# A change to a kernel

A Trainium2 kernel in raw Bass. Each change is traced through the code before it is run; then its result is given, and at the end why.

## The inputs

From the reference program:

~~~python
kernel_name = 'mk_gnn_preln_d1_gnn_r32_729cb2'
~~~

The reference program's inputs, by name, type and shape:

~~~text
x: float32 [3125, 160]
src: int32 [50000]
dst: int32 [50000]
edge_attr_4: float32 [50000, 4]
node_vec1: float32 [3125, 1]
L0_gnn_wm000: float32 [64, 1, 64]
L0_gnn_wm011: float32 [64, 1, 32]
L0_gnn_wm101: float32 [32, 1, 32]
L0_gnn_wm110: float32 [32, 1, 64]
L0_gnn_lm0: float32 [64, 64]
L0_gnn_lm1: float32 [32, 32]
L0_gnn_wu000: float32 [64, 64, 64]
L0_gnn_wu011: float32 [64, 32, 32]
L0_gnn_wu101: float32 [32, 64, 32]
L0_gnn_wu110: float32 [32, 32, 64]
L0_gnn_lu0: float32 [64, 64]
L0_gnn_lu1: float32 [32, 32]
~~~

## The kernel

This version passes the check below. Parts that the changes do not touch are left out, as marked.

~~~python
from contextlib import ExitStack
import numpy as np
import concourse.bass as bass
from concourse import mybir
def gnn_layer(nc, x, src, dst, edge_attr, wm000, wm011, wm101, wm110, lm0, lm1,
              wu000, wu011, wu101, wu110, lu0, lu1, out):
    f32, i32 = mybir.dt.float32, mybir.dt.int32
    ALU, ACT, AX = mybir.AluOpType, mybir.ActivationFunctionType, mybir.AxisListType
    N, D = x.shape
    E = src.shape[0]
    M0, M1 = lm0.shape[0], lm1.shape[0]
    V = 3 * M1
    P = 128
    NB = 25
    B = N // NB
    assert B * NB == N and B <= P and M0 + V == D
    EC = -(-E // P)
    TAIL = E - (P - 1) * EC
    assert 0 < TAIL <= EC
    SC = 17
    NSC = EC // SC
    assert NSC * SC == EC
    REC = 6
    GT = 2
    GE = GT * P
    NG = (E - NB) // GE + NB
    NSLOT = 8
    NPART = 4
    AHEAD = 3
    NT = NG * GT
    DUMP = P * NT
    NPAD = P * EC - E
    GH, GD, GR, GV = 0, D, 2 * D, 2 * D + 3 * M0
    GW = GV + M1
    HALF = GW // 2
    NCH = -(-GW // P)
    GREST = GW - (NCH - 1) * P
    MAGIC = 12582912.0
    FAN_M = M0 + M1
# ... lines 40 to 44 left out
    NC = C0 + C1
    TQ = 4
    HC = 16
    VA = M0 - 2 * HC
    NTC = NC - HC
    NQ = NTC // TQ
    assert 2 * M0 == P and NQ * TQ == NTC and VA % (2 * TQ) == 0
    h_dram = nc.dram_tensor("h_dram", (N, D), f32, kind="Internal").ap()
    t011_dram = nc.dram_tensor("t011_dram", (NB, B, M1 * M1), f32, kind="Internal").ap()
    h0t_dram = nc.dram_tensor("h0t_dram", (NB, M0, B), f32, kind="Internal").ap()
    rec_dram = nc.dram_tensor("rec_dram", (P * NT + NPAD, REC), f32, kind="Internal").ap()
    ctx = ExitStack()
    with ctx:
        def sb(name, shape, dt=f32):
            return ctx.enter_context(nc.sbuf_tensor(name, shape, dt))
        def sem(name):
            return ctx.enter_context(nc.semaphore(name))
        hx_sb = sb("hx_sb", [B, NB, D])
        G = sb("G", [P, NB, 2, HALF])
# ... lines 64 to 77 left out
        EARLY = 3 * SC
        HB = (NB + 1) // 2
        assert (NB + 1) * EARLY <= HB * EC
        ZB = -(-NT * REC // GW)
        early = ExitStack()
        def eb(name, shape, dt=f32):
            return early.enter_context(nc.sbuf_tensor(name, shape, dt))
# ... lines 85 to 109 left out
        big = early.enter_context(nc.sbuf_tensor("one_hot_blocks", [P, NB + 1, EC], f32))
        scan = early.enter_context(nc.sbuf_tensor("running_places", [P, HB, EC], f32))
        tst = scan[0:B, :, :].rearrange("p b t -> p (b t)")[:, 0:M1 * M1]
        cps_bank = early.enter_context(nc.psum_tensor("count_prefix", [P, 512], f32))
        cps = cps_bank[:, 0:2 * (NB + 1)].rearrange("p (i b) -> p i b", i=2)
        psH = early.enter_context(nc.psum_tensor("psH", [P, 512], f32))
        psL = early.enter_context(nc.psum_tensor("psL", [P, 512], f32))
        psT0 = early.enter_context(nc.psum_tensor("psT0", [P, 2, 512], f32))
        with early, nc.Block() as block:
            @block.sync
            def _(sp):
                sp.wait_ge(s["edge_memset"], 3)
                for tile, dram in ((src_i, src), (dst_i, dst)):
                    sp.dma_start(tile[0:P - 1, :], dram[0:(P - 1) * EC].rearrange("(p t) -> p t", t=EC)
                                 ).then_inc(s["edges_loaded"], 16)
                    sp.dma_start(tile[P - 1:P, 0:TAIL], dram[(P - 1) * EC:E].rearrange("(p t) -> p t", p=1)
                                 ).then_inc(s["edges_loaded"], 16)
                sp.dma_start(ea[0:P - 1, :, :], edge_attr[0:(P - 1) * EC, :].rearrange("(p t) c -> p t c", t=EC)
                             ).then_inc(s["attrs_loaded"], 16)
                sp.dma_start(ea[P - 1:P, 0:TAIL, :], edge_attr[(P - 1) * EC:E, :].rearrange("(p t) c -> p t c", p=1)
                             ).then_inc(s["attrs_loaded"], 16)
                sp.dma_start(hx_sb[:, :, :], x.rearrange("(b p) f -> p b f", p=B)).then_inc(s["nodes_loaded"], 16)
                sp.wait_ge(s["consts_made"], 1)
                sp.dma_start(rec_dram[0:P * NT, :].rearrange("(p t) c -> p (t c)", p=P),
                             G[:, 0:ZB, :, :].rearrange("p b i f -> p (b i f)")[:, 0:NT * REC]
                             ).then_inc(s["zero_sent"], 16)
                sp.wait_ge(s["weights_zeroed"], 2)
                wl = s["weights_loaded"]
                def rows(r0, n, c0, w):
                    done = 0
                    while done < n:
                        c, p = divmod(r0 + done, P)
                        m = min(n - done, P - p)
                        sp.dma_start(Wm[p:p + m, c, c0:c0 + w.shape[1]], w[done:done + m, :]).then_inc(wl, 16)
                        done += m
                        loads.append(1)
                rows(GH, M0, 0, lm0)
                rows(GD, M0, 0, wm000[:, 0, :])
                rows(GV, M1, 0, wm110[:, 0, :])
                for k in range(3):
                    rows(GH + M0 + k * M1, M1, M0 + k * M1, lm1)
                    rows(GD + M0 + k * M1, M1, M0 + k * M1, wm101[:, 0, :])
                    rows(GR + k * M0, M0, M0 + k * M1, wm011[:, 0, :])
                    sp.dma_start(L1[k * M1:(k + 1) * M1, k * M1:(k + 1) * M1], lu1).then_inc(wl, 16)
                sp.dma_start(L0[:, :], lu0).then_inc(wl, 16)
                for i in range(2):
                    sp.dma_start(W0[i * M0:(i + 1) * M0, 0:HC, :],
                                 wu000[i * HC:(i + 1) * HC].rearrange("u v w -> v u w")).then_inc(wl, 16)
                sp.dma_start(W0[:, HC:C0, :],
                             wu000[2 * HC:M0].rearrange("u v w -> (u v) w").rearrange("(c p) w -> p c w", p=P)
                             ).then_inc(wl, 16)
                sp.dma_start(W0[:, C0:NC, :], wu110.rearrange("u v w -> (u v) w").rearrange("(c p) w -> p c w", p=P)
                             ).then_inc(wl, 16)
                sp.dma_start(W011[:, :, :], wu011).then_inc(wl, 16)
                sp.dma_start(W101[:, :, :], wu101.rearrange("u v w -> v u w")).then_inc(wl, 16)
                n_weights.append(len(loads) + 3 + 7)
                sp.wait_ge(s["h_ready"], 2)
                sp.dma_start(h_dram.rearrange("(b p) f -> p b f", p=B), h_sb[:, :, :]).then_inc(s["h_stored"], 16)
                sp.sem_inc(hp["h0T_stored"], 16)
                sp.sem_inc(hp["T011_stored"], 16)
                with sp.Fori(0, NB) as b:
                    sp.wait_ge(hp["h_copied"], 2 * b + 2)
                    sp.dma_start(h0t_dram[bass.ds(b, 1), :, :].rearrange("b p f -> p b f"), h0T[:, None, :]
                                 ).then_inc(hp["h0T_stored"], 16)
                    sp.wait_ge(hp["T011_staged"], b + 2)
                    sp.dma_start(t011_dram[bass.ds(b, 1), :, :].rearrange("b p f -> p b f"), tst[:, None, :]
                                 ).then_inc(hp["T011_stored"], 16)
                sp.wait_ge(s["h_stored"], 16)
                sp.wait_ge(hp["T011_stored"], 16 * NB + 16)
                sp.wait_ge(hp["h0T_stored"], 16 * NB + 16)
            @block.gpsimd
            def _(pool):
                pool.memset(src_i[96:P, TAIL:EC], N).then_inc(s["edge_memset"], 1)
                pool.memset(dst_i[96:P, TAIL:EC], 0).then_inc(s["edge_memset"], 1)
                pool.memset(ea[96:P, TAIL:EC, :], 0.0).then_inc(s["edge_memset"], 1)
                pool.wait_ge(s["edge_memset"], 3)
                pool.memset(G[:, 0:ZB, :, :], 0.0).then_inc(s["consts_made"], 1)
                pool.memset(ones[:, :], 1.0).then_inc(s["consts_made"], 1)
                pool.memset(lower[:, :], 0.0).then_inc(s["consts_made"], 1)
                pool.memset(ident[:, :], 0.0).then_inc(s["consts_made"], 1)
                pool.wait_ge(s["consts_made"], 4)
                pool.affine_select(out=lower[:, :], in_=lower[:, :], compare_op=ALU.is_ge, fill=1.0,
                                   base=0, pattern=[[-1, P]], channel_multiplier=1).then_inc(s["consts_made"], 1)
                pool.affine_select(out=ident[:, :], in_=ident[:, :], compare_op=ALU.not_equal, fill=1.0,
                                   base=0, pattern=[[-1, P]], channel_multiplier=1).then_inc(s["consts_made"], 1)
                pool.iota(gidx[:, :], pattern=[[1, NG]], base=0, channel_multiplier=0,
                          allow_small_or_imprecise_dtypes=True).then_inc(s["consts_made"], 1)
                pool.wait_ge(s["consts_made"], 7)
                pool.memset(Wm[:, :, :], 0.0).then_inc(s["weights_zeroed"], 1)
                pool.memset(L1[:, :], 0.0).then_inc(s["weights_zeroed"], 1)
                pool.memset(G[:, ZB:NB, :, :], 0.0).then_inc(s["G_zeroed"], 1)
                pool.wait_ge(s["zero_sent"], 16)
                def step(t, slot):
                    pool.wait_ge(s[f"staged{slot}"], 4 * (t // 2 + 1))
                    for j in range(SC):
                        pool.indirect_dma_start(rec_dram, bass.IndirectOffsetOnAxis(ap=stage_row[:, slot, j:j + 1], axis=0),
                                                stage[:, slot, j, :], None).then_inc(s[f"scattered{slot}"], 16)
                with pool.Fori(0, NSC // 2) as i:
                    for slot in range(2):
                        pool.wait_ge(s[f"staged{slot}"], 4 * i + 4)
                        pool.sem_inc(s["scatters_begun"], 1)
                        for j in range(SC):
                            pool.indirect_dma_start(
                                rec_dram, bass.IndirectOffsetOnAxis(ap=stage_row[:, slot, j:j + 1], axis=0),
                                stage[:, slot, j, :], None).then_inc(s[f"scattered{slot}"], 16)
                for t in range(NSC // 2 * 2, NSC):
                    step(t, t % 2)
                pool.wait_ge(s["scattered0"], 16 * SC * ((NSC + 1) // 2))
                pool.wait_ge(s["scattered1"], 16 * SC * (NSC // 2))
            @block.scalar
            def _(act):
                act.wait_ge(s["attrs_loaded"], 32)
                act.wait_ge(s["edges_loaded"], 64)
                act.wait_ge(s["rows_ready"], 1)
                def step(c0, slot, value):
                    act.wait_ge(s[f"scattered{slot}"], value) if value is not None else None
                    cols = bass.ds(c0, SC)
                    act.activation(stage_row[:, slot, :], row_f[:, cols], ACT.Copy).then_inc(s[f"staged{slot}"], 1)
                    act.activation(stage[:, slot, :, 0], local[:, cols], ACT.Copy).then_inc(s[f"staged{slot}"], 1)
                    act.activation(stage[:, slot, :, 1].bitcast(i32), dst_i[:, cols], ACT.Copy
                                   ).then_inc(s[f"staged{slot}"], 1)
                    act.activation(stage[:, slot, :, 2:6], ea[:, cols, :], ACT.Copy).then_inc(s[f"staged{slot}"], 1)
                step(0, 0, None)
                step(SC, 1, None)
                step(2 * SC, 0, 16 * SC)
                act.wait_ge(s["rows_ready"], 2)
                step(3 * SC, 1, 16 * SC)
                act.wait_ge(s["var_ready"], 1)
                act.activation(mv[:, 3, :], mv[:, 1, :], ACT.Sqrt).then_inc(s["std_ready"], 1)
                act.wait_ge(s["weights_loaded"], 16 * n_weights[0])
                ws = s["weights_scaled"]
                n_scaled.append(0)
                def scaled(ap, c):
                    n_scaled[0] += 1
                    act.activation(ap, ap, ACT.Copy, scale=float(c)).then_inc(ws, 1)
                def scaled_rows(r0, n, c0, w, c):
                    done = 0
                    while done < n:
                        q, p = divmod(r0 + done, P)
                        m = min(n - done, P - p, P if p == 0 else 2 * M1 if p == 2 * M1 else M1)
                        scaled(Wm[p:p + m, q, c0:c0 + w], c)
                        done += m
                scaled_rows(GH, M0, 0, M0, 1 / np.sqrt(M0))
                scaled_rows(GD, M0, 0, M0, 1 / np.sqrt(FAN_M))
                scaled_rows(GV, M1, 0, M0, C3 / np.sqrt(FAN_M))
                for k in range(3):
                    scaled_rows(GH + M0 + k * M1, M1, M0 + k * M1, M1, 1 / np.sqrt(M1))
                    scaled_rows(GD + M0 + k * M1, M1, M0 + k * M1, M1, 1 / np.sqrt(FAN_M))
                    scaled_rows(GR + k * M0, M0, M0 + k * M1, M1, 1 / np.sqrt(FAN_M))
                scaled(W0[:, 0:C0, :], 1 / np.sqrt(FAN0))
                scaled(W0[:, C0:NC, :], C3 / np.sqrt(FAN0))
                scaled(W011[:, :, :], 1 / np.sqrt(FAN1))
                scaled(W101[:, :, :], 1 / np.sqrt(FAN1))
                scaled(L0[:, :], 1 / np.sqrt(M0))
                scaled(L1[:, :], 1 / np.sqrt(M1))
                with act.Fori(2, NSC // 2) as i:
                    for slot in range(2):
                        step(i * (2 * SC) + slot * SC, slot, i * (16 * SC))
                for t in range(NSC // 2 * 2, NSC):
                    step(t * SC, t % 2, 16 * SC * (t // 2))
            @block.tensor
            def _(pe):
                pe.wait_ge(s["consts_made"], 7)
                pe.wait_ge(s["counts_ready"], 1)
                pe.matmul(cps[:, 0, :], lower[:, :], cnt[:, :], start=True, stop=True)
                pe.matmul(cps[:, 1, :], ones[:, :], cnt[:, :], start=True, stop=True).then_inc(s["prefix_ready"], 1)
                pe.wait_ge(s["weights_scaled"], n_scaled[0])
                idn = ident[0:B, 0:B]
                with pe.Fori(0, NB) as b:
                    pe.wait_ge(hp["h_staged"], b + 1)
                    pe.transpose(psH[0:V, B:2 * B], hst[:, M0:D], idn)
                    pe.transpose(psH[0:M0, 0:B], hst[:, 0:M0], idn).then_inc(hp["h_transposed"], 1)
                    pe.wait_ge(hp["h_copied"], 2 * b + 2)
                    pe.wait_ge(hp["T011_staged"], b + 1)
                    for i in range(2):
                        last = pe.matmul(psT0[0:B, i, :], h0T[:, :],
                                         W011[:, i * 16:(i + 1) * 16, :].rearrange("p v w -> p (v w)"),
                                         start=True, stop=True)
                    last.then_inc(hp["T011_ready"], 1)
                    pe.wait_ge(hp["linear_added"], 2 * b + 2)
                    pe.matmul(psL[0:B, M0:D], h1T[:, :], L1[:, :], start=True, stop=True)
                    pe.matmul(psL[0:B, 0:M0], h0T[:, :], L0[:, :], start=True, stop=True
                              ).then_inc(hp["linear_ready"], 1)
            @block.vector
            def _(dve):
                n = [0]
                def link(ins):
                    n[0] += 1
                    ins.then_inc(s["v"], 1)
                    dve.wait_ge(s["v"], n[0])
# ... lines 300 to 341 left out
                    link(dve.tensor_scalar(t2[:, cs], t1[:, cs], MAGIC, None, ALU.add))
                    link(dve.tensor_scalar(t1[:, cs], t2[:, cs], -MAGIC, None, ALU.add))
                    link(dve.scalar_tensor_tensor(t2[:, cs], t1[:, cs], -float(P), src_f[:, cs],
                                                  ALU.mult, ALU.add))
                    link(dve.scalar_tensor_tensor(row_f[:, cs], t2[:, cs], float(NT), t1[:, cs], ALU.mult, ALU.add))
                    link(dve.tensor_scalar(t1[:, cs], blk[:, cs], float(NB), None, ALU.is_equal))
                    link(dve.tensor_scalar(t2[:, cs], src_f[:, cs], float(DUMP - NG * GE), None, ALU.add))
                    link(dve.tensor_tensor(t2[:, cs], t2[:, cs], row_f[:, cs], ALU.subtract))
                    link(dve.tensor_tensor(t2[:, cs], t2[:, cs], t1[:, cs], ALU.mult))
                    link(dve.tensor_tensor(row_f[:, cs], row_f[:, cs], t2[:, cs], ALU.add))
                    dve.sem_inc(s["rows_ready"], 1)
                rank_columns(0, EARLY, NB + 1)
                rank_columns(EARLY, EC, HB)
                dve.wait_ge(s["nodes_loaded"], 16)
                xv = hx_sb[:, :, :]
                xc = big[0:B, :, :].rearrange("p b t -> p (b t)")[:, 0:NB * D].rearrange("p (b f) -> p b f", f=D)
                sq = scan[0:B, :, :].rearrange("p b t -> p (b t)")[:, 0:NB * D].rearrange("p (b f) -> p b f", f=D)
                def each(a):
                    return a.unsqueeze(2).broadcast_to([B, NB, D])
                link(dve.tensor_reduce(mv[:, 0, :], xv, AX.X, ALU.add))
                link(dve.tensor_scalar(mv[:, 0, :], mv[:, 0, :], 1.0 / D, None, ALU.mult))
                link(dve.tensor_tensor(xc, xv, each(mv[:, 0, :]), ALU.subtract))
                link(dve.tensor_tensor(sq, xc, xc, ALU.mult))
                link(dve.tensor_reduce(mv[:, 1, :], sq, AX.X, ALU.add))
                link(dve.tensor_scalar(mv[:, 1, :], mv[:, 1, :], 1.0 / D, 1e-5, ALU.mult, ALU.add))
                dve.sem_inc(s["var_ready"], 1)
                dve.wait_ge(s["std_ready"], 1)
                link(dve.reciprocal(mv[:, 2, :], mv[:, 3, :]))
                link(dve.tensor_tensor(sq, xc, each(mv[:, 2, :]), ALU.mult))
                link(dve.tensor_scalar(xc, sq, 0.0, None, ALU.max))
                dve.tensor_copy(h_sb[:, :, 0:M0], xc[:, :, 0:M0]).then_inc(s["h_ready"], 1)
                dve.tensor_copy(h_sb[:, :, M0:D].rearrange("p b (k u) -> p b u k", k=3),
                                xc[:, :, M0:D].rearrange("p b (u k) -> p b u k", k=3)).then_inc(s["h_ready"], 1)
                link(dve.tensor_tensor(hx_sb[:, :, :], xv, xc, ALU.add))
                gview = big[:, :, :].rearrange("p b t -> p (b t)")[:, 0:NB * NG].rearrange("p (b g) -> p g b", b=NB)
                link(dve.tensor_tensor(gview, gidx[:, :].unsqueeze(2).broadcast_to([P, NG, NB]),
                                       incl[:, None, 0:NB].broadcast_to([P, NG, NB]), ALU.is_ge))
                link(dve.tensor_reduce(gidx[:, :], gview, AX.X, ALU.add))
                link(dve.tensor_scalar(gblk_i[:, :], gidx[:, :], float(NB - 1), None, ALU.min))
                dve.sem_inc(hp["T011_staged"], 1)
                dve.sem_inc(hp["linear_added"], 2)
                dve.wait_ge(s["h_ready"], 2)
                with dve.Fori(0, NB) as b:
                    at = bass.ds(b, 1)
                    dve.tensor_copy(hst[:, None, :], h_sb[:, at, :]).then_inc(hp["h_staged"], 1)
                    dve.wait_ge(hp["h_transposed"], b + 1)
                    dve.wait_ge(hp["h0T_stored"], b * 16 + 16)
                    dve.tensor_copy(h0T[:, :], psH[0:M0, 0:B]).then_inc(hp["h_copied"], 1)
                    dve.tensor_copy(h1T[:, :], psH[0:V, B:2 * B]).then_inc(hp["h_copied"], 1)
                    dve.wait_ge(hp["T011_ready"], b + 1)
                    dve.wait_ge(hp["T011_stored"], b * 16 + 16)
                    dve.tensor_copy(tst, psT0[0:B, :, :].rearrange("p i f -> p (i f)")).then_inc(hp["T011_staged"], 1)
                    dve.wait_ge(hp["linear_ready"], b + 1)
                    dve.tensor_tensor(hx_sb[:, at, 0:M0], hx_sb[:, at, 0:M0], psL[0:B, None, 0:M0], ALU.add
                                      ).then_inc(hp["linear_added"], 1)
                    hx1 = hx_sb[:, at, M0:D].rearrange("p b (u k) -> p b u k", k=3)
                    dve.tensor_tensor(hx1, hx1, psL[0:B, None, M0:D].rearrange("p b (k u) -> p b u k", k=3), ALU.add
                                      ).then_inc(hp["linear_added"], 1)
        sums = ExitStack()
        rec = sums.enter_context(nc.sbuf_tensor("rec", [P, NSLOT, GT, REC], f32))
        Z = sums.enter_context(nc.sbuf_tensor("Z", [P, NSLOT, GT, GW], f32))
        O = sums.enter_context(nc.sbuf_tensor("O", [P, NSLOT, GT, B], f32))
        rv = sums.enter_context(nc.sbuf_tensor("rv", [P, 2, GT, 3, M1], f32))
        nodes = sums.enter_context(nc.sbuf_tensor("node_numbers", [P, B], f32))
        gp = sums.enter_context(nc.psum_tensor("G_part", [P, NPART, 2, 512], f32))
        q = {n: sem(n) for n in (
            "numbers_made", "G_added", "products", "edge_products", "G_part_ready",
            "rv_step", "gathers_begun")}
        rec_in = [sem(f"rec_in{i}") for i in range(NSLOT)]
        gathered = [sem(f"gathered{i}") for i in range(NSLOT)]
        LOOPS, LEFT = divmod(NG, NSLOT)
        assert LEFT >= AHEAD and NSLOT % NPART == 0
        rec_rows = rec_dram[0:P * NT, :].rearrange("(p t) c -> p t c", p=P)
        def groups(eng, body):
            with eng.Fori(0, LOOPS) as i:
                for slot in range(NSLOT):
                    body(i * NSLOT + slot, i, slot)
            for slot in range(LEFT):
                body(LOOPS * NSLOT + slot, LOOPS, slot)
        with sums, nc.Block() as block:
            @block.sync
            def _(sp):
                def load(g, turn, slot):
                    sp.wait_ge(q["G_part_ready"], g + 1)
                    sp.dma_start(rec[:, slot, :, :], rec_rows[:, bass.ds(g * GT, GT), :]).then_inc(rec_in[slot], 16)
                groups(sp, load)
            @block.gpsimd
            def _(pool):
                pool.iota(nodes[:, :], pattern=[[1, B]], base=1, channel_multiplier=0,
                          allow_small_or_imprecise_dtypes=True).then_inc(q["numbers_made"], 1)
                def gather(g, turn, slot):
                    pool.wait_ge(q["G_part_ready"], g + 1)
                    pool.wait_ge(rec_in[slot], turn * 16 + 16)
                    pool.sem_inc(q["gathers_begun"], 1)
                    for j in range(GT):
                        pool.indirect_dma_start(
                            Z[:, slot, j, 0:D], None, h_dram,
                            bass.IndirectOffsetOnAxis(ap=rec[:, slot, j, 1:2].bitcast(i32), axis=0)
                        ).then_inc(gathered[slot], 16)
                groups(pool, gather)
            @block.scalar
            def _(act):
                def scale_rows(g, turn, slot):
                    act.wait_ge(gathered[slot], turn * (16 * GT) + 16 * GT)
                    for j in range(GT):
                        act.activation(Z[:, slot, j, GD:GD + D], Z[:, slot, j, GH:GH + D], ACT.Copy,
                                       scale=rec[:, slot, j, 5:6]).then_inc(q["edge_products"], 1)
                        for k in range(1, 3):
                            lo = GR + k * M0
                            act.activation(Z[:, slot, j, lo:lo + M0], Z[:, slot, j, GH:GH + M0], ACT.Copy,
                                           scale=rec[:, slot, j, 2 + k:3 + k]).then_inc(q["edge_products"], 1)
                groups(act, scale_rows)
            @block.tensor
            def _(pe):
                pe.sem_inc(q["G_part_ready"], NSLOT)
                def product(g, turn, slot):
                    pe.wait_ge(q["products"], 3 * g + 3)
                    pe.wait_ge(q["edge_products"], 3 * GT * g + 3 * GT)
                    pe.wait_ge(q["G_added"], g + 1)
                    for j in range(GT):
                        for i in range(2):
                            last = pe.matmul(gp[0:B, slot % NPART, i, 0:HALF], O[:, slot, j, :],
                                             Z[:, slot, j, i * HALF:(i + 1) * HALF], start=j == 0, stop=j == GT - 1)
                    last.then_inc(q["G_part_ready"], 1)
                groups(pe, product)
            @block.vector
            def _(dve):
                dve.sem_inc(q["G_added"], NPART)
                dve.wait_ge(q["numbers_made"], 1)
                def add(g, slot, at):
                    dve.wait_ge(q["G_part_ready"], g + 1 + NSLOT)
                    dve.wait_ge(q["G_added"], g + NPART)
                    dve.tensor_tensor(G[0:B, bass.ds(at, 1), :, :], G[0:B, bass.ds(at, 1), :, :],
                                      gp[0:B, slot % NPART:slot % NPART + 1, :, 0:HALF], ALU.add).then_inc(q["G_added"], 1)
                def products(g, turn, slot):
                    c = rec[:, slot, :, :]
                    zs = Z[:, slot, :, :]
                    h = slot % 2
                    dve.wait_ge(rec_in[slot], turn * 16 + 16)
                    dve.wait_ge(q["G_part_ready"], g + 1)
                    dve.tensor_tensor(O[:, slot, :, :], nodes[:, None, :].broadcast_to([P, GT, B]),
                                      c[:, :, 0:1].broadcast_to([P, GT, B]), ALU.is_equal).then_inc(q["products"], 1)
                    dve.wait_ge(gathered[slot], turn * (16 * GT) + 16 * GT)
                    dve.tensor_tensor(rv[:, h, :, :, :], zs[:, :, M0:D].rearrange("p j (k u) -> p j k u", k=3),
                                      c[:, :, 2:5].unsqueeze(3).broadcast_to([P, GT, 3, M1]), ALU.mult
                                      ).then_inc(q["rv_step"], 1)
                    dve.tensor_tensor(zs[:, :, GR:GR + M0], zs[:, :, 0:M0], c[:, :, 2:3].broadcast_to([P, GT, M0]),
                                      ALU.mult).then_inc(q["products"], 1)
                    dve.wait_ge(q["rv_step"], g + 1)
                    dve.tensor_reduce(zs[:, :, GV:GW], rv[:, h, :, :, :].rearrange("p j k u -> p j u k"), AX.X, ALU.add
                                      ).then_inc(q["products"], 1)
                def block_numbers(g0, n):
                    return nc.values_load_multi_w_load_instructions(
                        gblk_i[0:1, bass.ds(g0, n)], engines=[mybir.EngineType.DVE], min_val=0, max_val=NB - 1)[1]
                for g in range(AHEAD):
                    products(g, 0, g)
                with dve.Fori(0, LOOPS) as i:
                    at = block_numbers(i * NSLOT, NSLOT)
                    for slot in range(NSLOT):
                        g = i * NSLOT + slot
                        products(g + AHEAD, i + (slot + AHEAD) // NSLOT, (slot + AHEAD) % NSLOT)
                        add(g, slot, at[slot])
                at = block_numbers(LOOPS * NSLOT, LEFT)
                for slot in range(LEFT):
                    if slot + AHEAD < LEFT:
                        products(LOOPS * NSLOT + slot + AHEAD, LOOPS, slot + AHEAD)
                    add(LOOPS * NSLOT + slot, slot, at[slot])
        up = ExitStack()
        def ub(name, shape):
            return up.enter_context(nc.sbuf_tensor(name, shape, f32))
        Gs = ub("Gs", [B, 2, GW])
        hs = ub("hs", [B, 2, D])
        GT_ = ub("GT", [P, 2, NCH, B])
        a_sb = ub("agg", [B, 2, D])
        a00 = ub("a00", [B, 2, 2, M0])
        a0T = ub("a0T", [P, 2, B])
        hb = ub("hb", [P, HC, B])
        pairsT = ub("pairsT", [P, 2, HC, B])
        t011 = ub("t011", [B, 2, M1, M1])
        pairs = ub("pairs", [B, 2, NTC * P])
        q3 = ub("q3", [B, 3, M1 * M1])
        PT = ub("PT", [P, 2, TQ, B])
        sumT = ub("sumT", [P, 2, B])
        fold = ub("fold", [P, M0])
        prod = ub("prod", [B, 3, 2, M1, M1])
        vsum = ub("vsum", [B, 2, 3, M1])
        res = ub("res", [B, 2, D])
        psA = up.enter_context(nc.psum_tensor("psA", [P, 2, 512], f32))
        psO = up.enter_context(nc.psum_tensor("psO", [P, 2, 512], f32))
        psT = up.enter_context(nc.psum_tensor("psT", [P, 2, 512], f32))
        psP = up.enter_context(nc.psum_tensor("psP", [P, 2, 512], f32))
        u = {n: sem(n) for n in (
            "block_staged", "preparing", "prepared", "T101_ready", "T101_used", "products_by_vector",
            "products_by_pool", "vsum_ready", "pairs_by_vector", "pairs_by_pool", "pairs_by_scalar", "pool_step",
            "chunks_transposed", "chunks_copied", "chunks_summed", "res_ready", "res_stored",
            "hb_in", "loads_begun", "fold_made", "sums_copied", "out0_ready")}
        NPREP = 5
        out_v = out.rearrange("(b p) f -> p b f", p=B)
        PREP_AT = (0, 1, 2)
        T_AT = 3
        KP = 1
        stored = [sem("stored0"), sem("stored1")]
        t011_in = [sem("t011_in0"), sem("t011_in1")]
        hs_in = [sem("hs_in0"), sem("hs_in1")]
        def pipelined(eng, step):
            loops = (NB - 2) // 2
            with eng.Fori(0, loops) as i:
                for slot in range(2):
                    step(i * 2 + slot, slot, i * 2 + slot + 1)
            for b in range(2 * loops, NB):
                step(b, b % 2, b + 1 if b + 1 < NB else None)
        def from_second(eng, step):
            step(0, 0)
            loops = (NB - 2) // 2
            with eng.Fori(0, loops) as i:
                for n in range(2):
                    step(i * 2 + n + 1, 1 - n)
            for b in range(2 * loops + 1, NB):
                step(b, b % 2)
        def pairs_free(b):
            return 1 if isinstance(b, int) and b == 0 else b * NQ - NQ + 2
        def vectors(a, slot):
            return a[:, slot, M0:D].rearrange("p (k u) -> p k u", k=3)
        with up, nc.Block() as block:
            @block.scalar
            def _(act):
                act.sem_inc(u["chunks_copied"], 2)
                act.sem_inc(u["prepared"], 1)
                def stage(b, slot):
                    act.activation(Gs[:, slot, :], G[0:B, bass.ds(b, 1), :, :].rearrange("p b i f -> p (b i f)"),
                                   ACT.Copy).then_inc(u["block_staged"], 1)
                def prepare(b, slot, part):
                    act.wait_ge(u["preparing"], 3 * b + 1 + part)
                    def copy(dst, of):
                        act.activation(dst, of, ACT.Copy).then_inc(u["prepared"], 1)
                    if part == 0:
                        copy(GT_[:, slot, 0:4, :], psA[:, 0, 0:4 * B].rearrange("p (c n) -> p c n", c=4))
                        copy(GT_[0:GREST, slot, 4, :], psA[0:GREST, 1, 0:B])
                    elif part == 1:
                        copy(a_sb[:, slot, :], psA[0:B, 0, 0:D])
                        copy(a00[:, slot, :, :], psA[0:B, 0, None, 0:M0].broadcast_to([B, 2, M0]))
                    else:
                        copy(a0T[:, slot, :], psA[:, 1, 0:B])
                def pair(b, slot, r):
                    row = 2 * HC + r
                    act.activation(pairs[:, slot, r * M0:(r + 1) * M0], a_sb[:, slot, 0:M0], ACT.Copy,
                                   scale=hs[:, slot, row:row + 1]).then_inc(u["pairs_by_scalar"], 1)
                def all_pairs(b, slot, rows):
                    act.wait_ge(u["prepared"], NPREP * b + 4)
                    act.wait_ge(hs_in[slot], (b - slot) * 8 + 16)
                    for r in rows:
                        pair(b, slot, r)
                def step(b, slot, nxt):
                    for c in range(NQ):
                        act.wait_ge(u["chunks_transposed"], b * NQ + c + 1)
                        act.wait_ge(u["chunks_summed"], b * NQ + c + 1)
                        act.activation(PT[:, c % 2, :, :], psP[:, c % 2, 0:TQ * B].rearrange("p (c n) -> p c n", c=TQ),
                                       ACT.Copy).then_inc(u["chunks_copied"], 1)
                        if nxt is not None:
                            if c in PREP_AT:
                                prepare(nxt, 1 - slot, PREP_AT.index(c))
                            if c > 0:
                                all_pairs(nxt, 1 - slot, range(VA * (c - 1) // (NQ - 1), VA * c // (NQ - 1)))
                    if not isinstance(b, int) or b + 2 < NB:
                        stage(b + 2, slot)
                    act.wait_ge(u["chunks_summed"], b * NQ + NQ + 2)
                    act.activation(sumT[:, slot, :], psO[:, slot, 0:B], ACT.Copy).then_inc(u["sums_copied"], 1)
                for i in range(2):
                    half = slice(i * M0, (i + 1) * M0)
                    act.activation(fold[half, :], ident[half, half], ACT.Copy).then_inc(u["fold_made"], 1)
                stage(0, 0)
                for part in range(3):
                    prepare(0, 0, part)
                all_pairs(0, 0, range(VA))
                stage(1, 1)
                pipelined(act, step)
            @block.tensor
            def _(pe):
                pe.sem_inc(u["chunks_summed"], 2)
                idn = ident[0:B, 0:B]
                def prepare(b, slot, part):
                    if part == 0:
                        pe.wait_ge(u["block_staged"], b + 1)
                        pe.wait_ge(u["prepared"], NPREP * b + 1)
                        for c in range(4):
                            pe.transpose(psA[:, 0, c * B:(c + 1) * B], Gs[:, slot, c * P:(c + 1) * P], idn)
                        last = pe.transpose(psA[0:GREST, 1, 0:B], Gs[:, slot, 4 * P:GW], idn)
                    elif part == 1:
                        pe.wait_ge(u["prepared"], NPREP * b + 3)
                        for c in range(NCH):
                            k = P if c < NCH - 1 else GREST
                            last = pe.matmul(psA[0:B, 0, 0:D], GT_[0:k, slot, c, :], Wm[0:k, c, :],
                                             start=c == 0, stop=c == NCH - 1)
                    else:
                        pe.wait_ge(u["prepared"], NPREP * b + 5)
                        last = pe.transpose(psA[:, 1, 0:B], a00[:, slot, :, :].rearrange("p i v -> p (i v)"), idn)
                    last.then_inc(u["preparing"], 1)
                def first_products(b, slot):
                    pe.wait_ge(u["T101_used"], b + 1)
                    pe.wait_ge(u["prepared"], NPREP * b + 6)
                    for i in range(2):
                        last = pe.matmul(psT[0:B, i, :], a0T[0:M0, slot, :],
                                         W101[:, i * 16:(i + 1) * 16, :].rearrange("p u w -> p (u w)"),
                                         start=True, stop=True)
                    last.then_inc(u["T101_ready"], 1)
                def fold_sums(b, slot):
                    pe.wait_ge(u["sums_copied"], b + 1)
                    pe.matmul(psO[0:B, slot, P:P + M0], sumT[:, slot, :], fold[:, :], start=True, stop=True
                              ).then_inc(u["out0_ready"], 1)
                def step(b, slot):
                    nxt = b + 1 if not isinstance(b, int) or b + 1 < NB else None
                    pe.wait_ge(u["pairs_by_vector"], b + 1)
                    pe.wait_ge(u["res_ready"], 2 * b + 1)
                    chunks = iter(range(NC))
                    def sum_chunk(pairs_T, ch):
                        turn = next(chunks)
                        half = slice(turn % 2 * M0, (turn % 2 + 1) * M0)
                        return pe.matmul(psO[half, slot, 0:B], W0[:, ch, :], pairs_T,
                                         start=turn < 2, stop=turn >= NC - 2)
                    for c in range(NQ + 1):
                        if c < NQ:
                            pe.wait_ge(u["chunks_copied"], b * NQ + c + 1)
                            if 2 * TQ * c < VA:
                                pe.wait_ge(u["pairs_by_scalar"], VA * b + 2 * TQ * (c + 1))
                            else:
                                pe.wait_ge(u["pairs_by_pool"], b + 2)
                            for m in range(TQ):
                                ch = c * TQ + m
                                last = pe.transpose(psP[:, c % 2, m * B:(m + 1) * B],
                                                    pairs[:, slot, ch * P:(ch + 1) * P], idn)
                            last.then_inc(u["chunks_transposed"], 1)
                        if nxt is not None and c in PREP_AT:
                            prepare(nxt, 1 - slot, PREP_AT.index(c))
                        if nxt is not None and c == T_AT:
                            first_products(nxt, 1 - slot)
                        for ch in range(HC * c // (NQ + 1), HC * (c + 1) // (NQ + 1)):
                            sum_chunk(pairsT[:, slot, ch, :], ch)
                        if c == 1 and (not isinstance(b, int) or b > 0):
                            fold_sums(b - 1, 1 - slot)
                        if c > 0:
                            pe.wait_ge(u["chunks_copied"], b * NQ + c + 2)
                            for m in range(TQ):
                                last = sum_chunk(PT[:, (c - 1) % 2, m, :], HC + (c - 1) * TQ + m)
                            last.then_inc(u["chunks_summed"], 1)
                for part in range(3):
                    prepare(0, 0, part)
                first_products(0, 0)
                pe.wait_ge(u["fold_made"], 2)
                from_second(pe, step)
                fold_sums(NB - 1, (NB - 1) % 2)
            @block.gpsimd
            def _(pool):
                pool.sem_inc(u["pairs_by_pool"], 1)
                def make_pairs(b, slot):
                    pool.wait_ge(u["prepared"], NPREP * b + 4)
                    pool.wait_ge(hs_in[slot], (b - slot) * 8 + 16)
                    pool.wait_ge(u["chunks_summed"], pairs_free(b))
                    pool.wait_ge(u["pairs_by_pool"], b + 1)
                    a, h = a_sb[:, slot, :], hs[:, slot, :]
                    for k in range(3):
                        lo = M0 + k * M1
                        pool.tensor_tensor(q3[:, k, :].rearrange("p (u v) -> p u v", v=M1),
                                           h[:, lo:lo + M1].unsqueeze(2).broadcast_to([B, M1, M1]),
                                           a[:, None, lo:lo + M1].broadcast_to([B, M1, M1]), ALU.mult
                                           ).then_inc(u["pool_step"], 1)
                    pool.wait_ge(u["pool_step"], 4 * b + 3)
                    pool.tensor_tensor(q3[:, 0, :], q3[:, 0, :], q3[:, 1, :], ALU.add).then_inc(u["pool_step"], 1)
                    pool.wait_ge(u["pool_step"], 4 * b + 4)
                    pool.tensor_tensor(pairs[:, slot, VA * M0:NTC * P], q3[:, 0, :], q3[:, 2, :], ALU.add
                                       ).then_inc(u["pairs_by_pool"], 1)
                def products(b, slot):
                    pool.wait_ge(t011_in[slot], (b - slot) * 8 + 16)
                    pool.wait_ge(u["vsum_ready"], b + 1)
                    pool.tensor_tensor(prod[:, 0:KP, 0, :, :], t011[:, slot, None, :, :].broadcast_to([B, KP, M1, M1]),
                                       vectors(a_sb, slot)[:, 0:KP, :].unsqueeze(3).broadcast_to([B, KP, M1, M1]),
                                       ALU.mult).then_inc(u["products_by_pool"], 1)
                def step(b, slot, nxt):
                    products(b, slot)
                    if nxt is not None:
                        make_pairs(nxt, 1 - slot)
                make_pairs(0, 0)
                pipelined(pool, step)
            @block.vector
            def _(dve):
                dve.sem_inc(u["T101_used"], 1)
                dve.sem_inc(u["res_ready"], 4)
                dve.sem_inc(u["vsum_ready"], 1)
                def make_pairs(b, slot):
                    dve.wait_ge(u["prepared"], NPREP * b + 6)
                    dve.wait_ge(u["hb_in"], b * 32 + 32)
                    dve.wait_ge(u["chunks_summed"], pairs_free(b))
                    dve.tensor_tensor(pairsT[:, slot, :, :], hb[:, :, :], a0T[:, slot, None, :].broadcast_to([P, HC, B]),
                                      ALU.mult).then_inc(u["pairs_by_vector"], 1)
                def second_products(b, slot):
                    dve.wait_ge(u["T101_ready"], b + 1)
                    dve.wait_ge(hs_in[slot], (b - slot) * 8 + 16)
                    dve.wait_ge(u["vsum_ready"], b + 1)
                    dve.tensor_tensor(
                        prod[:, :, 1, :, :],
                        psT[0:B, :, :].rearrange("p i (c w) -> p (i c) w", w=M1)[:, None, :, :].broadcast_to([B, 3, M1, M1]),
                        vectors(hs, slot).unsqueeze(3).broadcast_to([B, 3, M1, M1]), ALU.mult
                    ).then_inc(u["T101_used"], 1)
                    dve.wait_ge(t011_in[slot], (b - slot) * 8 + 16)
                    dve.tensor_tensor(prod[:, KP:3, 0, :, :], t011[:, slot, None, :, :].broadcast_to([B, 3 - KP, M1, M1]),
                                      vectors(a_sb, slot)[:, KP:3, :].unsqueeze(3).broadcast_to([B, 3 - KP, M1, M1]),
                                      ALU.mult).then_inc(u["products_by_vector"], 1)
                def vector_sums(b, slot):
                    dve.wait_ge(u["T101_used"], b + 2)
                    dve.wait_ge(u["products_by_vector"], b + 1)
                    dve.wait_ge(u["products_by_pool"], b + 1)
                    dve.tensor_reduce(vsum[:, slot, :, :], prod[:, :, :, :, :].rearrange("p k i c w -> p k w (i c)"),
                                      AX.X, ALU.add).then_inc(u["vsum_ready"], 1)
                def finish(b, slot):
                    at = bass.ds(b, 1)
                    dve.wait_ge(u["out0_ready"], b + 1)
                    dve.wait_ge(u["res_stored"], b + 1)
                    dve.wait_ge(u["vsum_ready"], b + 2)
                    dve.tensor_tensor(res[:, slot, None, 0:M0], psO[0:B, slot, None, P:P + M0], hx_sb[:, at, 0:M0], ALU.add
                                      ).then_inc(u["res_ready"], 1)
                    dve.tensor_tensor(res[:, slot, None, M0:D].rearrange("p b (u k) -> p b u k", k=3),
                                      vsum[:, slot, :, :].rearrange("p k u -> p u k")[:, None, :, :],
                                      hx_sb[:, at, M0:D].rearrange("p b (u k) -> p b u k", k=3), ALU.add
                                      ).then_inc(u["res_ready"], 1)
                def step(b, slot):
                    second_products(b, slot)
                    vector_sums(b, slot)
                    if not isinstance(b, int) or b > 0:
                        finish(b - 1, 1 - slot)
                    if not isinstance(b, int) or b + 1 < NB:
                        make_pairs(b + 1, 1 - slot)
                make_pairs(0, 0)
                from_second(dve, step)
                finish(NB - 1, (NB - 1) % 2)
            @block.sync
            def _(sp):
                sp.sem_inc(u["res_stored"], 2)
                def load_hb(b):
                    for i in range(2):
                        rows = h0t_dram[bass.ds(b, 1), i * HC:(i + 1) * HC, :].rearrange("b u n -> b (u n)")
                        sp.dma_start(hb[i * M0:(i + 1) * M0, :, :].rearrange("p u n -> p (u n)")[:, None, :],
                                     rows[None, :, :].broadcast_to([M0, 1, HC * B])).then_inc(u["hb_in"], 16)
                def load(b, slot):
                    sp.dma_start(hs[:, slot, None, :], h_dram.rearrange("(b p) f -> p b f", p=B)[:, bass.ds(b, 1), :]
                                 ).then_inc(hs_in[slot], 16)
                    sp.dma_start(t011[:, slot, :, :].rearrange("p v w -> p (v w)")[:, None, :],
                                 t011_dram[bass.ds(b, 1), :, :].rearrange("b p f -> p b f")
                                 ).then_inc(t011_in[slot], 16)
                def step(b, slot, nxt):
                    if not isinstance(b, int) or b + 2 < NB:
                        sp.wait_ge(u["pairs_by_vector"], b + 2)
                        sp.sem_inc(u["loads_begun"], 1)
                        load_hb(b + 2)
                        sp.wait_ge(u["pairs_by_scalar"], b * VA + VA)
                        sp.sem_inc(u["loads_begun"], 1)
                        sp.wait_ge(u["pairs_by_pool"], b + 2)
                        sp.sem_inc(u["loads_begun"], 1)
                        sp.wait_ge(u["T101_used"], b + 2)
                        sp.sem_inc(u["loads_begun"], 1)
                        sp.wait_ge(u["products_by_pool"], b + 1)
                        sp.wait_ge(u["products_by_vector"], b + 1)
                        sp.sem_inc(u["loads_begun"], 1)
                        load(b + 2, slot)
                    sp.wait_ge(u["res_ready"], 2 * b + 6)
                    sp.dma_start(out_v[:, bass.ds(b, 1), :], res[:, slot, None, :]).then_inc(stored[slot], 16)
                    sp.wait_ge(stored[slot], (b - slot) * 8 + 16)
                    sp.sem_inc(u["res_stored"], 1)
                load(0, 0)
                load_hb(0)
                load(1, 1)
                sp.wait_ge(u["pairs_by_vector"], 1)
                load_hb(1)
                pipelined(sp, step)
                sp.wait_ge(stored[0], 16 * ((NB + 1) // 2))
                sp.wait_ge(stored[1], 16 * (NB // 2))
_INS = ["x", "src", "dst", "edge_attr_4"] + ["L0_gnn_" + n for n in (
    "wm000", "wm011", "wm101", "wm110", "lm0", "lm1", "wu000", "wu011", "wu101", "wu110", "lu0", "lu1")]
def kernel(**inputs):
    import concourse.bacc as _bacc
    from concourse.bass_utils import run_bass_kernel_spmd as _run
    nc = _bacc.Bacc("TRN2", target_bir_lowering=False, num_devices=1)
    arrays, args = {}, []
    for name in _INS:
        a = np.ascontiguousarray(inputs[name])
        arrays[f"in_{name}"] = a
        args.append(nc.dram_tensor(f"in_{name}", a.shape, mybir.dt.from_np(a.dtype), kind="ExternalInput").ap())
    shape = arrays["in_x"].shape
    args.append(nc.dram_tensor("out", shape, mybir.dt.float32, kind="ExternalOutput").ap())
    gnn_layer(nc, *args)
    r = _run(nc, [arrays], core_ids=[0])
    return r.results[0]["out"]
~~~

## The check

Each version is built for the chip and then run in the instruction-level simulator with its race detector on. The run must end, and the outputs must be finite and agree with the reference within bounds. A version can fail by a data race, a semaphore race, a deadlock, NaN or inf, wrong values, a read of memory that it has not written, or a refusal by the build. The simulator fills memory that was never written with NaN and refuses most reads of bytes that still belong to an earlier tile.

## Change 1, to the kernel above

~~~diff
--- before.py
+++ after.py
@@ -539,7 +539,7 @@
         out_v = out.rearrange("(b p) f -> p b f", p=B)
         PREP_AT = (0, 1, 2)
         T_AT = 3
-        KP = 1
+        KP = 2
         stored = [sem("stored0"), sem("stored1")]
         t011_in = [sem("t011_in0"), sem("t011_in1")]
         hs_in = [sem("hs_in0"), sem("hs_in1")]
@@ -695,7 +695,6 @@
                 def make_pairs(b, slot):
                     pool.wait_ge(u["prepared"], NPREP * b + 4)
                     pool.wait_ge(hs_in[slot], (b - slot) * 8 + 16)
-                    pool.wait_ge(u["chunks_summed"], pairs_free(b))
                     pool.wait_ge(u["pairs_by_pool"], b + 1)
                     a, h = a_sb[:, slot, :], hs[:, slot, :]
                     for k in range(3):
@@ -704,9 +703,11 @@
                                            h[:, lo:lo + M1].unsqueeze(2).broadcast_to([B, M1, M1]),
                                            a[:, None, lo:lo + M1].broadcast_to([B, M1, M1]), ALU.mult
                                            ).then_inc(u["pool_step"], 1)
+                def sum_pairs(b, slot):
                     pool.wait_ge(u["pool_step"], 4 * b + 3)
                     pool.tensor_tensor(q3[:, 0, :], q3[:, 0, :], q3[:, 1, :], ALU.add).then_inc(u["pool_step"], 1)
                     pool.wait_ge(u["pool_step"], 4 * b + 4)
+                    pool.wait_ge(u["chunks_summed"], pairs_free(b))
                     pool.tensor_tensor(pairs[:, slot, VA * M0:NTC * P], q3[:, 0, :], q3[:, 2, :], ALU.add
                                        ).then_inc(u["pairs_by_pool"], 1)
                 def products(b, slot):
@@ -716,10 +717,13 @@
                                        vectors(a_sb, slot)[:, 0:KP, :].unsqueeze(3).broadcast_to([B, KP, M1, M1]),
                                        ALU.mult).then_inc(u["products_by_pool"], 1)
                 def step(b, slot, nxt):
+                    if nxt is not None:
+                        make_pairs(nxt, 1 - slot)
                     products(b, slot)
                     if nxt is not None:
-                        make_pairs(nxt, 1 - slot)
+                        sum_pairs(nxt, 1 - slot)
                 make_pairs(0, 0)
+                sum_pairs(0, 0)
                 pipelined(pool, step)
             @block.vector
             def _(dve):
@@ -764,11 +768,11 @@
                                       ).then_inc(u["res_ready"], 1)
                 def step(b, slot):
                     second_products(b, slot)
+                    if not isinstance(b, int) or b + 1 < NB:
+                        make_pairs(b + 1, 1 - slot)
                     vector_sums(b, slot)
                     if not isinstance(b, int) or b > 0:
                         finish(b - 1, 1 - slot)
-                    if not isinstance(b, int) or b + 1 < NB:
-                        make_pairs(b + 1, 1 - slot)
                 make_pairs(0, 0)
                 from_second(dve, step)
                 finish(NB - 1, (NB - 1) % 2)
~~~

### Trace

1. Hunks in order.
 - `KP = 1` becomes 2. This moves the split of `prod[:, :, 0]` between Pool (`0:KP`) and Vector (`KP:3`).
 - Pool `make_pairs` loses its `chunks_summed` wait and ends after the three q3 products.
 - A new `sum_pairs` holds the `pool_step` waits, the `chunks_summed` wait and the write of `pairs`.
 - Pool `step` becomes make_pairs(b+1), products(b), sum_pairs(b+1). The prologue makes both calls for 0.
 - Vector `step` moves make_pairs(b+1) ahead of vector_sums(b) and finish(b-1).

2. KP operands. From the layout, M1=32, M0=64 and D=160. Pool writes `prod[:, 0:2, 0]` from t011 broadcast to [B,2,32,32] and vectors 0:2. Vector writes 2:3, with 3-KP=1. The three planes are covered once with no overlap. All operands are SBUF, so the Pool ban on PSUM is not touched. vector_sums waits on both product counters. The split closes.

3. Is q3 overwritten while an older sum reads it? make_pairs(b) keeps `pairs_by_pool >= b+1`. That counter starts at 1, so the value means sum_pairs(b-1) is complete. For b=0, 1 is met; for b=1, 2 comes from sum_pairs(0). `pool_step` is 4b before make_pairs(b), 4b+3 after its products and 4b+4 after the add; both waits match. The Trainium skill's GPSIMD page warns that consecutive Pool instructions are no barrier between cores; here semaphore waits stand on each dependency.

4. Is `pairs` written while PE transposes it? The moved wait stands before the write. `pairs_free(b)` = (b-1)*NQ+2, with NQ=6 if the chunk counts are M0²/128 and M1²/128. Against the initial 2, it means steps 0..b-2 are summed, including the step that last used this slot. Closed.

5. Do loads overwrite hs or t011 early? SP load(b+2) needs `pairs_by_pool >= b+2` (sum_pairs(b), which itself waited for the q3 products), then T101_used b+2 and both product counters b+1. Every reader is covered. load_hb(b+2) needs `pairs_by_vector >= b+2`, which is Vector make_pairs(b+1). Closed.

6. Can ACT overwrite `a_sb[slot]` for b+2 while Pool products(b) reads it later than before? ACT part 1 follows `preparing`, from PE step(b+1), which waited `res_ready >= 2b+3`. From 4, that is the first instruction of finish(b-1). In the new Vector order finish(b-1) still follows vector_sums(b), whose waits require products_by_pool and products_by_vector at b+1. Pool's q3 reads for b ended before sum_pairs(b), which precedes products(b). Closed.

7. PE formerly got extra order from pairs_by_vector. Is psO safe now? PE step(b) waits `res_ready >= 2b+1`, which is finish(b-2)'s first add, the psO reader. pairsT is guarded by `chunks_summed`, a0T by `prepared`. prod is guarded by `vsum_ready >= b+1` on both engines. vsum's old reader finish(b-2) still sits ahead of second_products(b) on Vector, and vector_sums(b) waits for T101_used from that later instruction. All hold without the old position.

8. Is there a deadlock from Vector make_pairs(b+1) coming first? It needs prepared 5(b+1)+6, which is ACT and PE step(b) up to c=2. PE step(b) needs pairs_by_vector b+1 and finish(b-2), both in Vector step(b-1). At c<=2, 8c<32 takes the scalar pairs. ACT at c=1 needs hs(b+1), loaded in SP step(b-1) before its res_ready wait. That load needs products(b-1), from Pool step(b-1) and the start of Vector step(b-1). hb(b+1) is loaded in SP step(b-1) too. No edge leads to vector_sums(b).

9. Pool side: make_pairs(b+1) before products(b) needs prepared 5(b+1)+4 and hs(b+1), neither of which needs products(b). sum_pairs(b+1) waits only on chunks through step b-1. PE's late chunks in step b-1 need sum_pairs(b-1), in Pool step(b-2), whose products(b-2) needs vector_sums(b-3). The dependency runs backward.

10. First trip: Vector step(0) wants prepared 11 and hb_in 64; load_hb(1) follows pairs_by_vector 1, given by the prologue. Middle, b=10: prepared 61, hb_in 384, chunks 62, all from step 10 or earlier. Last: Pool b=24 has nxt None and runs only products; Vector skips make_pairs at 24. SP step(22) loads 24 before waiting for res_ready 50, and finish(22) runs in Vector step(23) after make_pairs(24), whose hb is already requested. No cycle.

11. Could a wait be met by mixed increments? Loads on `t011_in[slot]`, `hs_in[slot]` and `hb_in` still start only after the previous waiters' products are counted. Closed.

12. The riskiest new access is Pool's later read of `a_sb[slot]` in products(b). `pe.wait_ge(u["res_ready"], 2 * b + 1)`, together with vector_sums' `products_by_pool` wait, closes it. Rounding does not change, since only placement moves. `rank_columns` is partly left out but untouched. The forecast is a pass.

Verdict before the run: it passes the check (chance of passing: 92 in 100).

### Result

The version failed with a data race.

~~~text
RaceCondition: Single-core race (core 0)
WRITE(agg) without proper synchronization with prior op READ(agg) which is Pool instruction #859, but this WRITE is only synchronized with Pool instructions through #855.
Prior Instruction I-2720 :  PL TensorTensor wait:S[vsum_ready]>=R[Pool_tmp_2700] out=[dt.float32@prod_set:[[6144, 125], [2048, 2], [1, 1024]]] in=[dt.float32@t011_set:[[2048, 125], [0, 2], [1, 1024]], dt.float32@agg_set+64:[[320, 125], [1, 64], [0, 32]]] op=AluOpType.mult  update:S[products_by_pool]++1
Current Instruction I-1797 : ACT Activation wait:S[preparing]>=R[Activation_tmp_1794] out=[dt.float32@agg_set:[[320, 125], [1, 160]]] in=[dt.float32@psA_set:[[1024, 125], [1, 160]], 0, 1, 0] func=ActivationFunctionType.Copy  update:S[prepared]++1
~~~

## Trying a fix

The WRITE is ACT's part 1 copy into `a_sb[:, slot, :]`, name `agg`; the unfinished READ is Pool #859 in `products`, which incremented `products_by_pool`. For block 2 over block 0, PE step(1) waits only `res_ready >= 3`, but the counter starts at 4: finish(-1) does not exist, so step 6's argument fails there. #855 fits sum_pairs(0), #856 to #858 the q3 products for block 1, #859 products(0). Before the change `pairs_by_vector >= 2` meant make_pairs(1), which stood after vector_sums(0); moving Vector's make_pairs forward lost that. A repair can order PE step(b) after vector_sums(b-1), that is `vsum_ready >= b + 1` from its initial 1. Placed at PE's step, it keeps the new Vector order and covers the Pool and Vector readers of `a_sb` alike.

~~~diff
--- before.py
+++ after.py
@@ -653,4 +653,5 @@
                     pe.wait_ge(u["pairs_by_vector"], b + 1)
                     pe.wait_ge(u["res_ready"], 2 * b + 1)
+                    pe.wait_ge(u["vsum_ready"], b + 1)
                     chunks = iter(range(NC))
                     def sum_chunk(pairs_T, ch):
~~~

At b=1 the new wait needs vector_sums(0), which waited for both product counters at 1, so ACT's write for block 2 follows every read for block 0. From b=2 on, `res_ready` already implied this. vector_sums(0) needs only PE's prologue and step(0), so no cycle appears. All increments of `vsum_ready` come from Vector in order, so later ones follow those counted. A second race hidden by the first is the main remaining risk. Chance of passing: 90 in 100.

The patched version passed the check.

The pass bears out the cause at block 2 and shows no second fault behind it; the patched version was not run on a chip. It cures the fault and keeps every line of the change. Only step(1) gains order, but PE's whole entry there waits for vector_sums(0), although only ACT's copy into `a_sb` needs it. A wait for `vsum_ready >= b` in ACT's `prepare`, before that copy, would be narrower; it is untested. There `b` names the block being prepared, so `b + 1` would ask block 2 for vector_sums(1), which on Vector stands behind make_pairs(2) and so behind that same preparation: a deadlock.

## Why change 1 failed

The rule comes from the code and the message: a write on one engine into a reused slot that another engine has read needs a wait chain from that read, and an initial credit that already meets a wait brings no such chain. Before the change, Vector's queue order put make_pairs(1) behind the waits of vector_sums(0). The Trainium skill's overview calls unsynchronised concurrent access by independent engines a real hazard, so a chip is exposed too; whether the late read would actually lose is not run.

The trace in hindsight. Step 6 went wrong. It asked about the right buffer and named the right wait, but closed it for general b: "that is the first instruction of finish(b-1)". It never substituted b=0, where the wait falls within the initial 4 that the step itself quotes.

Step 7 asked what `pairs_by_vector` used to order, yet did not test `a_sb`, so "All hold without the old position" is true only of the buffers it lists. Its psO claim survives, because steps 0 and 1 have no earlier reader of their slots. Step 10 ran the first trip for deadlock only, not for overwrites. Step 12 repeats step 6's closing line and falls with it. The patched version passes with Vector's make_pairs still ahead of vector_sums, so the new position was sound once the first trip had its wait.

To carry over. When an instruction that increments a semaphore is moved ahead of waits on its own engine, re-derive every reuse it ordered, and check the first trips separately wherever an initial credit already meets the other wait.
